# A change to a kernel

A Trainium2 kernel in raw Bass. Each change is traced through the code before it is run; then its result is given, and at the end why.

## The inputs

From the reference program:

~~~python
kernel_name = 'mk_seq_postln_d1_jaxref_r8_86fc22'
~~~

The reference program's inputs, by name, type and shape:

~~~text
L0_attn_x: float32 [16, 256, 128]
L0_attn_wq: float32 [128, 128]
L0_attn_bq: float32 [128]
L0_attn_wk: float32 [128, 128]
L0_attn_bk: float32 [128]
L0_attn_wv: float32 [128, 128]
L0_attn_bv: float32 [128]
L0_attn_wo: float32 [128, 128]
L0_attn_bo: float32 [128]
L0_ffn_Wg: float32 [128, 8]
L0_ffn_W1: float32 [8, 128, 256]
L0_ffn_b1: float32 [8, 256]
L0_ffn_W2: float32 [8, 256, 128]
L0_ffn_b2: float32 [8, 128]
~~~

## The kernel

This version passes the check below. Parts that the changes do not touch are left out, as marked.

~~~python
from contextlib import ExitStack
import numpy as np
import concourse.bass as bass
from concourse import mybir
F32 = mybir.dt.float32
F32R = mybir.dt.float32r
BF16 = mybir.dt.bfloat16
ALU = mybir.AluOpType
ACT = mybir.ActivationFunctionType
AXIS = mybir.AxisListType
P = 128
BATCHES, SEQ, D = 16, 256, 128
HEADS = 16
HD = D // HEADS
TILES = SEQ // P
ROWS = 32
GROUPS = 4
PAIRS = BATCHES // 2
PAIR = 2 * SEQ
SLOT = 32
EXPERTS, HIDDEN = 8, 256
HT = HIDDEN // P
UNITS = EXPERTS * HT
EPS = 1e-5
SCALE = float(1.0 / np.sqrt(np.float32(HD)))
MASKED = -1e30
BANK = 512
FRAME = 288
STEPS = 6
LAG = 8
BY_PAIR = dict(
    load_x=-1520, load_tokens=92, expand=(-190, -179, -167, -156, -145, -134, -122, -111, -100, -89, -77, -66),
    project=(-548, -514, -499, -410), values=-227,
    split_x=-1248, high_qk=(-451, -316), copy_v=-79,
    term=(-529, -497, -401, -364),
    low_x=-675, rotate=(-478, -348), low_qk=(-391, -286), add_bo=502)
BY_BATCH = dict(
    set_max=338, load_w=370,
    attend=(1, 36, 130, 174, 209, 248), turn_max=310, times_v=(676, 690, 726, 769), turn_o=814, turn_attn=857,
    project_o=938, turn_x1=1098, route=1136,
    exponent=(441, 482, 522, 560, 598, 636), copy_max=330, copy_o=795, copy_attn=868, norm1=1037, copy_x1=1118,
    high_w=230,
    take_max=(22, 34, 60, 120, 155, 168, 194, 213, 234, 261, 274, 288), normalise=826, residual1=950, shift1=1015,
    copy_logits=1150, low_w=250,
    cut=(463, 535, 548, 590, 621, 659), root1=1000)
FIRST_BY_ACT = (1, 3, 5, 7, 9, 11)
W_PARTS = 4
W_SPLIT = 2
W_LOAD = (0, 5)
CHUNKS = ((0, 8), (8, 16))
BY_CHUNK = dict(save_scores=380, turn_scores=340, routing_exp=14, copy_scores=360,
                routing=tuple(4 + 16 * k for k in range(18)))
BEGIN = 16 * FRAME + 480
PAIR_FRAME = 512
UNIT = 32
HIDS = 4
PARTS = 4
EXPERT_LAYER = dict(
    load_scores=tuple(UNIT * (4 * k + 8) - PAIR_FRAME for k in range(PARTS)), store=896,
    hidden=tuple(UNIT * i for i in range(UNITS)), add_unit=tuple(UNIT * (i + 3) for i in range(UNITS)), turn_y=704,
    split_x1=288 - PAIR_FRAME, relu=tuple(UNIT * i for i in range(UNITS)),
    hidden_high=tuple(UNIT * (i + 1) for i in range(UNITS)), norm2=832,
    low_x1=320 - PAIR_FRAME, hidden_low=tuple(UNIT * (i + 2) for i in range(UNITS)),
    scale_y=tuple(UNIT * (2 * e + 5) for e in range(EXPERTS)), moments2=768, shift2=820,
    add_y=tuple(UNIT * (2 * e + 6) for e in range(EXPERTS)), root2=800)
def beats(steps, stride, count, begin=0):
    out = {}
    for n in range(count):
        for k, s in enumerate(steps if isinstance(steps, tuple) else (steps,)):
            out.setdefault(begin + n * stride + s, []).append((n, k))
    return out
AT = {name: beats(steps, 2 * FRAME, PAIRS) for name, steps in BY_PAIR.items()}
AT |= {name: beats(steps, FRAME, BATCHES) for name, steps in BY_BATCH.items()}
AT |= {name: beats(steps, PAIR_FRAME, PAIRS, BEGIN) for name, steps in EXPERT_LAYER.items()}
AT["attend"] = beats(BY_BATCH["attend"], FRAME, BATCHES + (LAG + STEPS - 1) // STEPS)
for name, step in BY_CHUNK.items():
    AT[name] = beats(step, (CHUNKS[1][1] - CHUNKS[0][1]) * FRAME, len(CHUNKS),
                     (CHUNKS[0][1] - 1) * FRAME + BY_BATCH["copy_logits"])
FIRST = min(min(at) for at in AT.values())
LAST = max(max(at) for at in AT.values()) + 1
def due(name, beat):
    return AT[name].get(beat, ())
PASSING = ("turn_max", "project", "values", "turn_o", "turn_attn", "project_o", "turn_x1", "route", "turn_scores")
FILL = {}
for _beat in range(FIRST, LAST):
    for _name in PASSING:
        for _n, _k in due(_name, _beat):
            FILL[_name, _n, _k] = len(FILL)
def head_order():
    order = []
    for a in range(2):
        for j in range(4):
            for i in range(2):
                h = 4 * (2 * a + i) + j
                order += [h * HD + d for d in range(HD)]
    return np.array(order)
SCORE_STEPS = ((True, 0, 1), (True, 0, 0), (False, None, 1), (False, None, 0), (True, 1, 1), (True, 1, 0))
assert LAG % STEPS == 2
def wide_slot(h):
    g, j = h // 4, h % 4
    return SCORE_STEPS.index((True, g // 2, j // 2)) * 2 * BANK + j % 2 * BANK + g % 2 * SEQ
def narrow_slot(h):
    g, j = h // 4, h % 4
    return SCORE_STEPS.index((False, None, j // 2)) * 2 * BANK + j % 2 * BANK + g * P
def layer(nc, xT_in, x, wqkv, b4, bv, wo, bo, wg, w1, b1, w2, b2, rope, mask, ident, score_rows, out):
    with ExitStack() as ctx:
        def sb(name, shape, dt=F32):
            return ctx.enter_context(nc.sbuf_tensor(name, shape, dt))
        def banks(name, n):
            return ctx.enter_context(nc.psum_tensor(name, [P, n, BANK], F32))
        def sem(name):
            return ctx.enter_context(nc.semaphore(name))
        NW = 5 * D
        wqkv_high = sb("wqkv_high", [P, NW], F32R)
        wqkv_low = sb("wqkv_low", [P, NW], F32R)
        b4_sb = sb("b4_sb", [P, 4])
        bv_sb = sb("bv_sb", [P, 1])
        wo_sb = sb("wo_sb", [P, D])
        bo_sb = sb("bo_sb", [P, D])
        wg_sb = sb("wg_sb", [P, EXPERTS])
        rope_sb = sb("rope_sb", [P, 2, SEQ])
        mask_bf = sb("mask_bf", [P, P], BF16)
        ident_sb = sb("ident_sb", [P, P])
        ident_bf = sb("ident_bf", [P, P], BF16)
        neg_half = sb("neg_half", [P, 4])
        exp_spare = sb("exp_spare", [P, 1])
        rank = sb("rank", [P, EXPERTS])
        early = sb("early", [P, 8 * PAIR])
        xT = early[:, 0:2 * PAIR].rearrange("p (b q) -> p b q", b=2)
        terms = early[:, 2 * PAIR:6 * PAIR].rearrange("p (w i q) -> p w i q", w=2, i=2)
        rot = early[:, 6 * PAIR:8 * PAIR].rearrange("p (w q) -> p w q", w=2)
        score_all = early[:].rearrange("p (e q) -> p e q", e=EXPERTS)
        x_bo = sb("x_bo", [P, 2, 2 * TILES, D])
        xT_high = sb("xT_high", [P, 2, PAIR], F32R)
        xT_low = sb("xT_low", [P, 2, PAIR], F32R)
        parts = sb("parts", [P, 4, PAIR], F32R)
        spread = sb("spread", [P, 2, 2, GROUPS, PAIR], F32R)
        v_aug = sb("v_aug", [P, 2, 2 * TILES, HEADS * SLOT + 16])
        row_max = sb("row_max", [P, 2, TILES, HEADS])
        wide_max = sb("wide_max", [P, 1])
        neg_max = sb("neg_max", [HEADS, 2, SEQ], F32R)
        probs = sb("probs", [P, 2, STEPS * 2 * BANK])
        oT = sb("oT", [P, 2 * SEQ])
        recip = sb("recip", [P, TILES * HEADS])
        attn = sb("attn", [P, TILES, D])
        attnT = sb("attnT", [P, SEQ])
        z1 = sb("z1", [P, 2, TILES, D])
        stats1 = sb("stats1", [P, TILES, 6])
        mv1 = sb("mv1", [P, 2, TILES, 2])
        var1 = sb("var1", [P, 2, TILES])
        rstd1 = sb("rstd1", [P, 2, TILES])
        shift1 = sb("shift1", [P, 2, TILES])
        x1 = sb("x1", [P, 2, TILES, D])
        x1T = sb("x1T", [P, BATCHES * SEQ])
        CT = (CHUNKS[0][1] - CHUNKS[0][0]) * TILES
        logits = sb("logits", [P, BATCHES * TILES, EXPERTS])
        r_top = sb("r_top", [P, CT])
        r_exp = sb("r_exp", [P, CT, EXPERTS])
        r_a = sb("r_a", [P, CT, EXPERTS])
        r_b = sb("r_b", [P, CT, EXPERTS])
        r_m = sb("r_m", [P, CT])
        r_hot = sb("r_hot", [P, CT, EXPERTS])
        score = sb("score", [P, CT, EXPERTS])
        scoreT = sb("scoreT", [P, 2, P])
        w1_high = sb("w1_high", [P, UNITS, P], F32R)
        w1_low = sb("w1_low", [P, UNITS, P], F32R)
        w2_high = sb("w2_high", [P, UNITS, D], F32R)
        w2_low = sb("w2_low", [P, UNITS, D], F32R)
        b1_sb = sb("b1_sb", [P, UNITS])
        b2_sb = sb("b2_sb", [P, EXPERTS])
        def reuse(base, at, shape, dt=F32):
            n = int(np.prod(shape))
            letters = "abcd"[:len(shape)]
            flat = base[:].bitcast(F32) if base.dtype != F32 else base[:]
            dims = len(flat.shape) - 1
            if dims > 1:
                names = "wxyz"[:dims]
                flat = flat.rearrange(f"p {' '.join(names)} -> p ({' '.join(names)})")
            flat = flat[:, at:at + n]
            if len(shape) > 1:
                sizes = {c: s for c, s in zip(letters[1:], shape[1:])}
                flat = flat.rearrange(f"p ({' '.join(letters)}) -> p {' '.join(letters)}", **sizes)
            return flat if dt == F32 else flat.bitcast(dt)
        x1T_high = [xT_high[:, 0, :], xT_high[:, 1, :]]
        x1T_low = [xT_low[:, 0, :], xT_low[:, 1, :]]
        hid = reuse(probs, 0, (HIDS, PAIR))
        y_scaled = reuse(probs, HIDS * PAIR, (2, PAIR))
        z2T = reuse(probs, HIDS * PAIR + 2 * PAIR, (2, PAIR))
        out_tok = reuse(probs, HIDS * PAIR + 4 * PAIR, (2, 2 * TILES, D))
        hid_high = spread[:, 0, 0]
        hid_low = spread[:, 0, 1]
        stats2 = sb("stats2", [P, 2 * TILES, 6])
        mv2 = sb("mv2", [P, 2 * TILES, 2])
        var2 = sb("var2", [P, 2 * TILES])
        rstd2 = sb("rstd2", [P, 2 * TILES])
        shift2 = sb("shift2", [P, 2 * TILES])
        wqkv_sb = reuse(probs, 0, (NW,))
        mask_sb = reuse(probs, NW, (P,))
        bv_all = reuse(probs, NW + P, (P,))
        w_raw = reuse(x1T, BATCHES * SEQ // 2, (UNITS, P))
        ps_max = banks("ps_max", 3)
        ps_score = banks("ps_score", 2)
        ps_pv = banks("ps_pv", 1)
        ps_pass = banks("ps_pass", 2)
        ps_hid = [ps_max[:, 0, :], ps_max[:, 1, :], ps_max[:, 2, :]]
        ps_y = [ps_score[:, 0, :], ps_score[:, 1, :]]
        wqkv_loaded = sem("wqkv_loaded")
        rope_loaded = sem("rope_loaded")
        mask_loaded = sem("mask_loaded")
        tables_loaded = sem("tables_loaded")
        w_loaded = sem("w_loaded")
        w_high = sem("w_high")
        w_split = sem("w_split")
        wqkv_ready = sem("wqkv_ready")
        neg_half_set = sem("neg_half_set")
        spread_cleared = [sem("spread_cleared0"), sem("spread_cleared1")]
        v_zeroed = sem("v_zeroed")
        v_cleared = sem("v_cleared")
        wqkv_high_ready = sem("wqkv_high_ready")
        setup_act = sem("setup_act")
        setup_dve = sem("setup_dve")
        bo_full = sem("bo_full")
        bo_ready = sem("bo_ready")
        xT_loaded = [sem("xT_loaded0"), sem("xT_loaded1")]
        x_loaded = [sem("x_loaded0"), sem("x_loaded1")]
        x_high_ready = sem("x_high_ready")
        x_low_ready = sem("x_low_ready")
        x_bo_ready = sem("x_bo_ready")
        pass_full = [sem("pass_full0"), sem("pass_full1")]
        pass_read = [sem("pass_read0"), sem("pass_read1")]
        rot_ready = sem("rot_ready")
        high_ready = sem("high_ready")
        low_ready = sem("low_ready")
        spread_set = [[sem(f"spread_set{i}{half}") for half in range(2)] for i in range(2)]
        max_full = [sem("max_full0"), sem("max_full1"), sem("max_full2")]
        max_read = [sem("max_read0"), sem("max_read1"), sem("max_read2")]
        max_set = [sem("max_set0"), sem("max_set1")]
        scores_full = sem("scores_full")
        exp_done = sem("exp_done")
        cut_done = sem("cut_done")
        pv_full = sem("pv_full")
        pv_read = sem("pv_read")
        recip_ready = sem("recip_ready")
        stats_step = sem("stats_step")
        var_ready = sem("var_ready")
        rstd1_ready = sem("rstd1_ready")
        shift1_ready = sem("shift1_ready")
        x1_ready = sem("x1_ready")
        route_step = sem("route_step")
        route_shifted = sem("route_shifted")
        route_last = sem("route_last")
        route_exp = sem("route_exp")
        scored = sem("scored")
        score_saved = sem("score_saved")
        score_loaded = [sem(f"score_loaded{k}") for k in range(PARTS)]
        x1_high_ready = sem("x1_high_ready")
        x1_split = sem("x1_split")
        hid_full = sem("hid_full")
        hid_ready = sem("hid_ready")
        hid_high_ready = sem("hid_high_ready")
        hid_split = sem("hid_split")
        unit_added = sem("unit_added")
        y_scaled_ready = sem("y_scaled_ready")
        y_added = sem("y_added")
        emit_full = sem("emit_full")
        ln2_step = sem("ln2_step")
        var2_ready = sem("var2_ready")
        rstd2_ready = sem("rstd2_ready")
        shift2_ready = sem("shift2_ready")
        out_ready = sem("out_ready")
        stored = [sem("stored0"), sem("stored1")]
        N_TABLES = 16 * 6
        def bank_of(*fill):
            return FILL[fill] % 2
        def filled(eng, *fill):
            eng.wait_ge(pass_full[FILL[fill] % 2], FILL[fill] // 2 + 1)
        def emptied(eng, *fill):
            eng.wait_ge(pass_read[FILL[fill] % 2], FILL[fill] // 2 + 1)
        def block_rows(p, k):
            g, s = k // 3, k % 3
            first, step = ((1, 1), (1, 2), (0, 2))[s]
            src = parts[g * ROWS:(g + 1) * ROWS, first:first + step + 1:step, :]
            return spread[s:P:4, p % 2, :, g, :].bitcast(F32), src.bitcast(F32)
        def max_bank(s, half):
            f = 2 * s + half
            return f % 3, f // 3
        def run(at_beat):
            for beat in range(FIRST, LAST):
                at_beat(beat)
        block = ctx.enter_context(nc.Block())
        @block.sync
        def _(sp):
            def load_x(p):
                i = p % 2
                if p >= 2:
                    sp.wait_ge(x_high_ready, p - 1)
                    sp.wait_ge(x_low_ready, p - 1)
                sp.dma_start(xT[:, i, :], xT_in[p]).then_inc(xT_loaded[i], 16)
            def load_tokens(p):
                i = p % 2
                if p >= 2:
                    emptied(sp, "project_o", 2 * p - 3, 0)
                src = x[2 * p:2 * p + 2].rearrange("a (t p) d -> p (a t) d", p=P)
                sp.dma_start(x_bo[:, i], src).then_inc(x_loaded[i], 16)
            def load_w(k):
                if k == 0:
                    src, dst = w1.rearrange("e d h -> d e h"), w_raw.rearrange("p (e t) q -> p e (t q)", t=HT)
                else:
                    sp.wait_ge(w_split, W_PARTS)
                    src, dst = w2.rearrange("e (t p) d -> p (e t) d", p=P), w_raw
                sp.dma_start(dst, src).then_inc(w_loaded, 16)
            def expand(p, k):
# ... lines 313 to 318 left out
                dst, src = block_rows(p, k)
                sp.dma_start(dst, src).then_inc(spread_set[p % 2][k // 6], 16)
            def set_max(n):
                p = n // 2
                emptied(sp, "turn_max", n, 0)
                for g in range(GROUPS):
                    dst = spread[ROWS - 1:P:ROWS, p % 2, 0, g, n % 2 * SEQ:(n % 2 + 1) * SEQ]
                    sp.dma_start(dst.bitcast(F32), neg_max[4 * g:4 * g + 4, n % 2, :].bitcast(F32)
                                 ).then_inc(max_set[n % 2], 16)
            def save_scores(c):
                sp.wait_ge(scored, c + 1)
                emptied(sp, "turn_scores", c, 0)
                lo, hi = CHUNKS[c]
                tiles = (hi - lo) * TILES
                dst = score_rows[:, lo * SEQ:hi * SEQ].rearrange("e (t q) -> t e q", q=P)
                for t in range(tiles):
                    sp.dma_start(dst[t], scoreT[t * EXPERTS:(t + 1) * EXPERTS, c, :]).then_inc(score_saved, 16)
# ... lines 336 to 340 left out
                rows = slice(k * EXPERTS // PARTS, (k + 1) * EXPERTS // PARTS)
                src = score_rows[rows, p * PAIR:(p + 1) * PAIR]
                sp.dma_start(score_all[:, rows, :], src.partition_broadcast(P)).then_inc(score_loaded[k], 16)
            def store(p):
                sp.wait_ge(out_ready, (p + 1) * 2 * TILES)
                dst = out[2 * p:2 * p + 2].rearrange("a (t p) d -> p (a t) d", p=P)
                sp.dma_start(dst, out_tok[:, p % 2]).then_inc(stored[p % 2], 16)
            load_x(0)
            sp.dma_start(wqkv_sb, wqkv).then_inc(wqkv_loaded, 16)
            sp.dma_start(b4_sb[:], b4).then_inc(rope_loaded, 16)
            sp.dma_start(rope_sb[:], rope).then_inc(rope_loaded, 16)
            sp.dma_start(ident_sb[:], ident).then_inc(mask_loaded, 16)
            sp.dma_start(mask_sb, mask).then_inc(mask_loaded, 16)
            sp.dma_start(bv_sb[:], bv).then_inc(tables_loaded, 16)
            sp.dma_start(wo_sb[:], wo).then_inc(tables_loaded, 16)
            sp.dma_start(bo_sb[:], bo.partition_broadcast(P)).then_inc(tables_loaded, 16)
            sp.dma_start(wg_sb[:], wg).then_inc(tables_loaded, 16)
            sp.dma_start(b1_sb[:], b1).then_inc(tables_loaded, 16)
            sp.dma_start(b2_sb[:], b2).then_inc(tables_loaded, 16)
            def at_beat(beat):
                for p, _ in due("load_x", beat):
                    if p:
                        load_x(p)
                for n, _ in due("load_w", beat):
                    if n in W_LOAD:
                        load_w(W_LOAD.index(n))
                for p, k in due("expand", beat):
                    if p or k not in FIRST_BY_ACT:
                        expand(p, k)
                for n, _ in due("set_max", beat):
                    set_max(n)
                for p, _ in due("load_tokens", beat):
                    load_tokens(p)
                for c, _ in due("save_scores", beat):
                    save_scores(c)
                for p, k in due("load_scores", beat):
                    load_scores(p, k)
                for p, _ in due("store", beat):
                    store(p)
            run(at_beat)
            for i in range(2):
                sp.wait_ge(stored[i], 16 * PAIRS // 2)
        @block.tensor
        def _(pe):
            def fill(*name):
                f = FILL[name]
                if f >= 2:
                    pe.wait_ge(pass_read[f % 2], f // 2)
                return ps_pass[:, f % 2, :], pass_full[f % 2]
            def turn(dst, src, n=P):
                return pe.transpose(dst, src, ident_sb[:n, :n])
            def products(dst, w_high, w_low, rows_high, rows_low, start, stop):
                pe.matmul(dst, w_high, rows_high, start=start, stop=False)
                pe.matmul(dst, w_low, rows_high, start=False, stop=False)
                return pe.matmul(dst, w_high, rows_low, start=False, stop=stop)
            def project(p, k):
                i = p % 2
                bank, full = fill("project", p, k)
                if k == 0:
                    pe.wait_ge(x_low_ready, p + 1)
                    if p == 0:
                        pe.wait_ge(wqkv_ready, 1)
                cols = slice(k * D, (k + 1) * D)
                products(bank, wqkv_high[:, cols], wqkv_low[:, cols], xT_high[:, i, :], xT_low[:, i, :],
                         True, True).then_inc(full, 1)
            def values(p):
                i = p % 2
                bank, full = fill("values", p, 0)
                pe.wait_ge(x_low_ready, p + 1)
                for t in range(2 * TILES):
                    toks = slice(t * P, (t + 1) * P)
                    dst = bank[:, t * D:(t + 1) * D]
                    pe.matmul(dst, xT_high[:, i, toks], wqkv_high[:, 4 * D:], start=True, stop=False)
                    pe.matmul(dst, xT_high[:, i, toks], wqkv_low[:, 4 * D:], start=False, stop=False)
                    last = pe.matmul(dst, xT_low[:, i, toks], wqkv_high[:, 4 * D:], start=False, stop=True)
                last.then_inc(full, 1)
            def attend(s):
                n, m = s // STEPS, s % STEPS
                wide = m < 4
                maxima = n < BATCHES
                work = []
                if maxima:
                    if s == 0:
                        pe.wait_ge(setup_act, 1)
                        pe.wait_ge(setup_dve, 1)
                        pe.matmul(ps_pv[:, 0, 0:D], bv_all, wo_sb[:], start=True, stop=True).then_inc(bo_full, 1)
                    if m in (0, 2) and n % 2 == 0:
                        pe.wait_ge(spread_set[n // 2 % 2][m // 2], 6 * 16 * (n // 4 + 1))
                    for half in range(2):
                        bank, before = max_bank(s, half)
                        if before:
                            pe.wait_ge(max_read[bank], before)
                        dst = ps_max[:, bank, :].rearrange("p (g q) -> p g q", q=SEQ if wide else P)
                        count = 2 if wide else 4
                        if wide:
                            dst = dst[:, :, P:]
                        pe.matmul(dst, ident_bf[:], mask_bf[:].unsqueeze(1).to_broadcast([P, count, P]),
                                  start=True, stop=False, skip_group_check=True)
                ns, ms = (s - LAG) // STEPS, (s - LAG) % STEPS
                score = s >= LAG
                if score:
                    if ms == 0:
                        pe.wait_ge(max_set[ns % 2], GROUPS * 16 * (ns // 2 + 1))
                    if s > LAG:
                        pe.wait_ge(exp_done, s - LAG)
                for i in range(2 if wide else 4):
                    for half in range(2):
                        if maxima:
                            c0 = n % 2 * SEQ
                            bank, before = max_bank(s, half)
                            j = 2 * (m % 2) + half if wide else 2 * (m - 4) + half
                            g = m // 2 * 2 + i if wide else i
                            rows = slice(j * ROWS, j * ROWS + ROWS - 1)
                            qs = slice(c0 + P, c0 + SEQ) if wide else slice(c0, c0 + P)
                            keys = slice(c0, c0 + SEQ) if wide else slice(c0, c0 + P)
                            width = SEQ if wide else P
                            mm = pe.matmul(ps_max[:, bank, i * width:(i + 1) * width],
                                           spread[rows, n // 2 % 2, 0, g, qs], spread[rows, n // 2 % 2, 1, g, keys],
                                           start=False, stop=True, skip_group_check=True)
                            if i == (1 if wide else 3):
                                mm.then_inc(max_full[bank], 1)
                    if score:
                        last = scores(ns, ms, i)
                if score:
                    last.then_inc(scores_full, 1)
            def scores(n, step, i):
                wide, pair, side = SCORE_STEPS[step]
                c0 = n % 2 * SEQ
                for half in range(2):
                    j = 2 * side + half
                    g = 2 * pair + i if wide else i
                    rows = slice(j * ROWS, (j + 1) * ROWS)
                    keys = slice(c0, c0 + P) if wide else slice(c0 + P, c0 + SEQ)
                    qs = slice(c0, c0 + SEQ) if wide else slice(c0 + P, c0 + SEQ)
                    width = SEQ if wide else P
                    last = pe.matmul(ps_score[:, half, i * width:(i + 1) * width],
                                     spread[rows, n // 2 % 2, 1, g, keys], spread[rows, n // 2 % 2, 0, g, qs],
                                     start=True, stop=True)
                return last
            def turn_max(n):
                bank, full = fill("turn_max", n, 0)
                b, before = max_bank(n * STEPS + STEPS - 1, 1)
                pe.wait_ge(max_read[b], before + 1)
                for t in range(TILES):
                    last = turn(bank[0:HEADS, t * P:(t + 1) * P], row_max[:, n % 2, t, :])
                last.then_inc(full, 1)
            def times_v(n, big):
                if n == 0 and big == 0:
                    pe.wait_ge(bo_ready, 1)
                if big == 0:
                    pe.wait_ge(cut_done, STEPS * (n + 1))
# ... lines 492 to 496 left out
                for part in range(2):
                    for j in range(4):
# ... lines 499 to 501 left out
                        if part == 0:
                            at = wide_slot(h)
                            rows, dst = probs[:, n % 2, at:at + SEQ], ps_pv[j * ROWS:(j + 1) * ROWS, 0, a * SEQ:(a + 1) * SEQ]
                        else:
                            at = narrow_slot(h)
                            rows, dst = probs[:, n % 2, at:at + P], ps_pv[j * ROWS:(j + 1) * ROWS, 0, a * SEQ + P:(a + 1) * SEQ]
                        last = pe.matmul(dst, v, rows, start=(i == 0 and part == 0), stop=(i == 1 and part == 1),
                                         skip_group_check=True)
                if big == 3:
                    last.then_inc(pv_full, 1)
            def turn_o(n):
                bank, full = fill("turn_o", n, 0)
                pe.wait_ge(pv_read, n + 1)
                for t in range(TILES):
                    for a in range(2):
                        last = turn(bank[:, (2 * t + a) * P:(2 * t + a + 1) * P], oT[:, a * SEQ + t * P:a * SEQ + (t + 1) * P])
                last.then_inc(full, 1)
            def turn_attn(n):
                emptied(pe, "turn_o", n, 0)
                bank, full = fill("turn_attn", n, 0)
                for t in range(TILES):
                    last = turn(bank[:, t * P:(t + 1) * P], attn[:, t, :])
                last.then_inc(full, 1)
            def project_o(n):
                emptied(pe, "turn_attn", n, 0)
                bank, full = fill("project_o", n, 0)
                for t in range(TILES):
                    last = pe.matmul(bank[:, t * P:(t + 1) * P], attnT[:, t * P:(t + 1) * P], wo_sb[:], start=True, stop=True)
                last.then_inc(full, 1)
            def turn_x1(n):
                bank, full = fill("turn_x1", n, 0)
                pe.wait_ge(x1_ready, (n + 1) * TILES)
                for t in range(TILES):
                    last = turn(bank[:, t * P:(t + 1) * P], x1[:, n % 2, t, :])
                last.then_inc(full, 1)
            def route(n):
                emptied(pe, "turn_x1", n, 0)
                bank, full = fill("route", n, 0)
                for t in range(TILES):
                    toks = slice(n * SEQ + t * P, n * SEQ + (t + 1) * P)
                    last = pe.matmul(bank[:, t * EXPERTS:(t + 1) * EXPERTS], x1T[:, toks], wg_sb[:], start=True, stop=True)
                last.then_inc(full, 1)
            def turn_scores(c):
                bank, full = fill("turn_scores", c, 0)
                pe.wait_ge(scored, c + 1)
                turn(bank[:, 0:P], score[:].rearrange("p t e -> p (t e)")).then_inc(full, 1)
            def hidden(p, i):
                u = p * UNITS + i
                if i == 0:
                    pe.wait_ge(x1_split, p + 1)
                    if p == 0:
                        pe.wait_ge(w_split, 2 * W_PARTS)
                        for half in range(2):
                            b, before = max_bank(BATCHES * STEPS - 1, half)
                            pe.wait_ge(max_read[b], before + 1)
                        b, before = max_bank(BATCHES * STEPS - 2, 1)
                        pe.wait_ge(max_read[b], before + 1)
                if u >= 3:
                    pe.wait_ge(hid_ready, u - 2)
                products(ps_hid[u % 3], w1_high[:, i, :], w1_low[:, i, :], x1T_high[p % 2], x1T_low[p % 2],
                         True, True).then_inc(hid_full, 1)
            def add_unit(p, i):
                e = p * EXPERTS + i // HT
                pe.wait_ge(hid_split, p * UNITS + i + 1)
                if p == 0 and i == 0:
                    pe.wait_ge(exp_done, BATCHES * STEPS)
                if i % HT == 0 and e >= 2:
                    pe.wait_ge(y_scaled_ready, e - 1)
                products(ps_y[e % 2], w2_high[:, i, :], w2_low[:, i, :], hid_high[:, i % HIDS, :],
                         hid_low[:, i % HIDS, :], i % HT == 0, i % HT == HT - 1).then_inc(unit_added, 1)
            def turn_y(p):
                pe.wait_ge(y_added, (p + 1) * EXPERTS)
                if p == 0:
                    pe.wait_ge(pv_read, BATCHES)
                else:
                    pe.wait_ge(out_ready, p * 2 * TILES)
                for t in range(2 * TILES):
                    last = turn(ps_pv[:, 0, t * P:(t + 1) * P], z2T[:, p % 2, t * P:(t + 1) * P])
                last.then_inc(emit_full, 1)
            def at_beat(beat):
                for n, m in due("attend", beat):
                    if n * STEPS + m < BATCHES * STEPS + LAG:
                        attend(n * STEPS + m)
                for n, _ in due("turn_max", beat):
                    turn_max(n)
                for p, k in due("project", beat):
                    project(p, k)
                for p, _ in due("values", beat):
                    values(p)
                for n, k in due("times_v", beat):
                    times_v(n, k)
                for n, _ in due("turn_o", beat):
                    turn_o(n)
                for n, _ in due("turn_attn", beat):
                    turn_attn(n)
                for n, _ in due("project_o", beat):
                    project_o(n)
                for n, _ in due("turn_x1", beat):
                    turn_x1(n)
                for n, _ in due("route", beat):
                    route(n)
                for c, _ in due("turn_scores", beat):
                    turn_scores(c)
                for p, i in due("hidden", beat):
                    hidden(p, i)
                for p, i in due("add_unit", beat):
                    add_unit(p, i)
                for p, _ in due("turn_y", beat):
                    turn_y(p)
            run(at_beat)
        @block.scalar
        def _(act):
            def copy_pass(dst, n, fill, scale=1.0):
                filled(act, *fill)
                bank = bank_of(*fill)
                return act.activation(dst, ps_pass[0:dst.shape[0], bank, 0:n], ACT.Copy, scale=scale
                                      ).then_inc(pass_read[bank], 1)
            def split_x(p):
                i = p % 2
                act.wait_ge(xT_loaded[i], 16 * (p // 2 + 1))
                if p >= 2:
                    filled(act, "values", p - 2, 0)
                    filled(act, "project", p - 2, 3)
                act.activation(xT_high[:, i, :], xT[:, i, :], ACT.Copy).then_inc(x_high_ready, 1)
            def high_qk(p, w):
                i = p % 2
                act.wait_ge(rot_ready, 2 * p + w + 1)
                if p:
                    for half in range(2):
                        act.wait_ge(spread_set[1 - i][half], 6 * 16 * ((p - 1) // 2 + 1))
                act.activation(parts[:, 1 + w, :], rot[:, w, :], ACT.Copy).then_inc(high_ready, 1)
            def copy_v(p):
                filled(act, "values", p, 0)
                if p >= 2:
                    act.wait_ge(pv_full, 2 * p - 2)
# ... lines 637 to 642 left out
            def copy_max(n):
                if n >= 2:
                    act.wait_ge(max_set[n % 2], GROUPS * 16 * (n // 2))
                copy_pass(neg_max[:, n % 2, :], SEQ, ("turn_max", n, 0), scale=-1.0)
# ... lines 647 to 655 left out
            def copy_o(n):
                act.wait_ge(pv_full, n + 1)
                if n:
                    filled(act, "turn_o", n - 1, 0)
                act.activation(oT[:], ps_pv[:, 0, :], ACT.Copy).then_inc(pv_read, 1)
            def copy_attn(n):
                if n:
                    filled(act, "project_o", n - 1, 0)
                copy_pass(attnT[:], SEQ, ("turn_attn", n, 0))
            def norm1(n):
                act.wait_ge(shift1_ready, n + 1)
                if n >= 2:
                    filled(act, "turn_x1", n - 2, 0)
                for t in range(TILES):
                    act.activation(x1[:, n % 2, t, :], z1[:, n % 2, t, :], ACT.Identity, bias=shift1[:, n % 2, t:t + 1],
                                   scale=rstd1[:, n % 2, t:t + 1]).then_inc(x1_ready, 1)
            def copy_x1(n):
                if n == BATCHES // 2:
                    act.wait_ge(w_split, 2 * W_PARTS)
                copy_pass(x1T[:, n * SEQ:(n + 1) * SEQ], SEQ, ("turn_x1", n, 0))
            def routing_exp(c):
                act.wait_ge(route_shifted, c + 1)
                act.activation(r_exp[:], r_a[:], ACT.Exp).then_inc(route_exp, 1)
            def copy_scores(c):
                copy_pass(scoreT[:, c, :], P, ("turn_scores", c, 0))
            def expand_first():
                act.wait_ge(low_ready, 2)
                act.wait_ge(spread_cleared[0], 2)
                for k in FIRST_BY_ACT:
                    dst, src = block_rows(0, k)
                    act.dma_start(dst, src).then_inc(spread_set[0][k // 6], 16)
            def setup_mask():
                act.wait_ge(mask_loaded, 32)
                act.activation(ident_bf[:], ident_sb[:], ACT.Copy)
                act.activation(mask_bf[:], mask_sb, ACT.Copy).then_inc(setup_act, 1)
            def high_w(k):
                part = slice(k % W_PARTS * UNITS // W_PARTS, (k % W_PARTS + 1) * UNITS // W_PARTS)
                act.wait_ge(w_loaded, 16 * (k // W_PARTS + 1))
                act.activation((w1_high, w2_high)[k // W_PARTS][:, part, :], w_raw[:, part, :], ACT.Copy).then_inc(w_high, 1)
            def split_x1(p):
                if p >= 2:
                    act.wait_ge(hid_full, (p - 1) * UNITS)
                emptied(act, "turn_x1", 2 * p + 1, 0)
                act.activation(x1T_high[p % 2], x1T[:, p * PAIR:(p + 1) * PAIR], ACT.Copy).then_inc(x1_high_ready, 1)
# ... lines 700 to 707 left out
            def hidden_high(p, i):
                u = p * UNITS + i
                act.wait_ge(hid_ready, u + 1)
                if u >= HIDS:
                    act.wait_ge(unit_added, u - HIDS + 1)
                act.activation(hid_high[:, u % HIDS, :], hid[:, u % HIDS, :], ACT.Copy).then_inc(hid_high_ready, 1)
            def norm2(p):
                act.wait_ge(shift2_ready, p + 1)
                if p >= 2:
                    act.wait_ge(stored[p % 2], 16 * (p // 2))
                for t in range(2 * TILES):
                    act.activation(out_tok[:, p % 2, t, :], ps_pv[:, 0, t * P:(t + 1) * P], ACT.Identity,
                                   bias=shift2[:, t:t + 1], scale=rstd2[:, t:t + 1]).then_inc(out_ready, 1)
            act.wait_ge(neg_half_set, 1)
# ... lines 722 to 724 left out
            def at_beat(beat):
                for n, m in due("exponent", beat):
                    exponent(n * STEPS + m)
                for p, _ in due("split_x", beat):
                    split_x(p)
                    if p == 0:
                        setup_mask()
                for p, w in due("high_qk", beat):
                    high_qk(p, w)
                    if p == 0 and w == 1:
                        expand_first()
                for n, _ in due("high_w", beat):
                    if 0 <= n - W_SPLIT < 2 * W_PARTS:
                        high_w(n - W_SPLIT)
                for p, _ in due("copy_v", beat):
                    copy_v(p)
                for n, _ in due("copy_max", beat):
                    copy_max(n)
                for n, _ in due("copy_o", beat):
                    copy_o(n)
                for n, _ in due("copy_attn", beat):
                    copy_attn(n)
                for n, _ in due("norm1", beat):
                    norm1(n)
                for n, _ in due("copy_x1", beat):
                    copy_x1(n)
                for c, _ in due("routing_exp", beat):
                    routing_exp(c)
                for c, _ in due("copy_scores", beat):
                    copy_scores(c)
                for p, _ in due("split_x1", beat):
                    split_x1(p)
                for p, i in due("relu", beat):
                    relu(p, i)
                for p, i in due("hidden_high", beat):
                    hidden_high(p, i)
                for p, _ in due("norm2", beat):
                    norm2(p)
            run(at_beat)
        @block.vector
        def _(dve):
            def term(p, k):
# ... lines 767 to 771 left out
                dve.scalar_tensor_tensor(
                    out=terms[:, w, i, :].rearrange("p (b q) -> p b q", b=2),
                    in0=ps_pass[:, bank, :].rearrange("p (b q) -> p b q", b=2), scalar=b4_sb[:, k:k + 1],
                    in1=rope_sb[:, i, :].unsqueeze(1).to_broadcast([P, 2, SEQ]), op0=ALU.add, op1=ALU.mult,
                ).then_inc(pass_read[bank], 1)
            def take_max(s, half):
# ... lines 778 to 790 left out
            def normalise(n):
# ... lines 792 to 798 left out
                dve.tensor_tensor(attn[:].rearrange("p t (h d) -> p (t h) d", d=HD), o[:, :, 0:HD],
                                  recip[:].unsqueeze(2).to_broadcast([P, TILES * HEADS, HD]), ALU.mult
                                  ).then_inc(pass_read[bank], 1)
            def residual1(n):
# ... lines 803 to 820 left out
            def shift(n):
                dve.wait_ge(rstd1_ready, n + 1)
                c = n % 2
                dve.scalar_tensor_tensor(out=shift1[:, c, :], in0=mv1[:, c, :, 0], scalar=-1.0, in1=rstd1[:, c, :],
                                         op0=ALU.mult, op1=ALU.mult).then_inc(shift1_ready, 1)
            def copy_logits(n):
                filled(dve, "route", n, 0)
                bank = bank_of("route", n, 0)
                dve.tensor_copy(logits[:, n * TILES:(n + 1) * TILES, :].rearrange("p t e -> p (t e)"),
                                ps_pass[:, bank, 0:TILES * EXPERTS]).then_inc(pass_read[bank], 1)
            def routing(c, k):
                lo, hi = CHUNKS[c]
                rows = logits[:, lo * TILES:hi * TILES, :]
                shape = [P, CT, EXPERTS]
                ranks = rank[:].unsqueeze(1).to_broadcast(shape)
                def done(step):
                    dve.wait_ge(route_step, c * 11 + step)
                def spread_over(v):
                    return v[:].unsqueeze(2).to_broadcast(shape)
                if k == 0:
                    emptied(dve, "route", hi - 1, 0)
# ... lines 842 to 894 left out
            def low_x1(p):
                dve.wait_ge(x1_high_ready, p + 1)
                dve.tensor_tensor(x1T_low[p % 2], x1T[:, p * PAIR:(p + 1) * PAIR], x1T_high[p % 2].bitcast(F32),
                                  ALU.subtract).then_inc(x1_split, 1)
            def hidden_low(p, i):
                u = p * UNITS + i
                dve.wait_ge(hid_high_ready, u + 1)
                dve.tensor_tensor(hid_low[:, u % HIDS, :], hid[:, u % HIDS, :],
                                  hid_high[:, u % HIDS, :].bitcast(F32), ALU.subtract).then_inc(hid_split, 1)
# ... lines 904 to 914 left out
            def moments2(p):
# ... lines 916 to 918 left out
                for t in range(2 * TILES):
                    dve.bn_stats(stats2[:, t, :], ps_pv[:, 0, t * P:(t + 1) * P]).then_inc(ln2_step, 1)
                for t in range(2 * TILES):
                    dve.wait_ge(ln2_step, p * 4 * TILES + t + 1)
# ... lines 923 to 925 left out
            def shift_2(p):
                dve.wait_ge(rstd2_ready, p + 1)
                dve.scalar_tensor_tensor(out=shift2[:], in0=mv2[:, :, 0], scalar=-1.0, in1=rstd2[:], op0=ALU.mult,
                                         op1=ALU.mult).then_inc(shift2_ready, 1)
            def rotate_first(w):
                emptied(dve, "project", 0, 2 * w)
                emptied(dve, "project", 0, 2 * w + 1)
                dve.tensor_tensor(rot[:, w, :], terms[:, w, 0, :], terms[:, w, 1, :], ALU.add).then_inc(rot_ready, 1)
            def low_first():
                for w in range(2):
                    dve.wait_ge(high_ready, w + 1)
                    dve.tensor_tensor(parts[:, 3 * w, :], rot[:, w, :], parts[:, 1 + w, :].bitcast(F32),
                                      ALU.subtract).then_inc(low_ready, 1)
            def add_bv():
                dve.wait_ge(tables_loaded, N_TABLES)
                dve.tensor_copy(bv_all, bv_sb[:].to_broadcast([P, P])).then_inc(setup_dve, 1)
                dve.wait_ge(bo_full, 1)
                dve.tensor_tensor(bo_sb[:], bo_sb[:], ps_pv[:, 0, 0:D], ALU.add).then_inc(bo_ready, 1)
            def low_w(k):
                part = slice(k % W_PARTS * UNITS // W_PARTS, (k % W_PARTS + 1) * UNITS // W_PARTS)
                dve.wait_ge(w_high, k + 1)
                dve.tensor_tensor((w1_low, w2_low)[k // W_PARTS][:, part, :], w_raw[:, part, :],
                                  (w1_high, w2_high)[k // W_PARTS][:, part, :].bitcast(F32), ALU.subtract).then_inc(w_split, 1)
# ... lines 949 to 953 left out
            def at_beat(beat):
                for n, f in due("take_max", beat):
                    take_max(n * STEPS + f // 2, f % 2)
                for p, k in due("term", beat):
                    term(p, k)
                    if p == 0 and k % 2:
                        rotate_first(k // 2)
                    if p == 0 and k == 3:
                        low_first()
                        add_bv()
                for n, _ in due("low_w", beat):
                    if 0 <= n - W_SPLIT < 2 * W_PARTS:
                        low_w(n - W_SPLIT)
                for n, _ in due("normalise", beat):
                    normalise(n)
                for n, _ in due("residual1", beat):
                    residual1(n)
                for n, _ in due("shift1", beat):
                    shift(n)
                for n, _ in due("copy_logits", beat):
                    copy_logits(n)
                for c, k in due("routing", beat):
                    routing(c, k)
                for p, _ in due("low_x1", beat):
                    low_x1(p)
                for p, i in due("hidden_low", beat):
                    hidden_low(p, i)
                for p, _ in due("moments2", beat):
                    moments2(p)
                for p, _ in due("shift2", beat):
                    shift_2(p)
                for p, e in due("scale_y", beat):
                    scale_y(p, e)
            run(at_beat)
        @block.gpsimd
        def _(pool):
            def low_x(p):
                i = p % 2
                pool.wait_ge(x_high_ready, p + 1)
                pool.tensor_tensor(xT_low[:, i, :], xT[:, i, :], xT_high[:, i, :].bitcast(F32), ALU.subtract
                                   ).then_inc(x_low_ready, 1)
            def add_bo(p):
                i = p % 2
                pool.wait_ge(x_loaded[i], 16 * (p // 2 + 1))
                if p == 0:
                    pool.wait_ge(bo_ready, 1)
                pool.tensor_tensor(x_bo[:, i], x_bo[:, i], bo_sb[:].unsqueeze(1).to_broadcast([P, 2 * TILES, D]),
                                   ALU.add).then_inc(x_bo_ready, 1)
            def rotate(p, w):
                emptied(pool, "project", p, 2 * w)
                emptied(pool, "project", p, 2 * w + 1)
                if p:
                    pool.wait_ge(high_ready, 2 * (p - 1) + w + 1)
                pool.tensor_tensor(rot[:, w, :], terms[:, w, 0, :], terms[:, w, 1, :], ALU.add).then_inc(rot_ready, 1)
            def low_qk(p, w):
                pool.wait_ge(high_ready, 2 * p + w + 1)
                pool.tensor_tensor(parts[:, 3 * w, :], rot[:, w, :], parts[:, 1 + w, :].bitcast(F32),
                                   ALU.subtract).then_inc(low_ready, 1)
            def cut(s):
                n, m = s // STEPS, s % STEPS
                pool.wait_ge(exp_done, s + 1)
                wide = SCORE_STEPS[m][0]
                part = probs[:, n % 2, m * 2 * BANK:(m + 1) * 2 * BANK]
                part = part.rearrange("p (h q) -> p h q", q=SEQ if wide else P)[:, :, 0:P]
                pool.affine_select(out=part, in_=part, compare_op=ALU.is_ge, fill=0.0, base=0,
                                   pattern=[[0, 4 if wide else 8], [1, P]], channel_multiplier=-1).then_inc(cut_done, 1)
            def root1(n):
                c = n % 2
                pool.wait_ge(var_ready, n + 1)
                if n >= 2:
                    pool.wait_ge(x1_ready, (n - 1) * TILES)
                pool.tensor_tensor(rstd1[:, c, :], var1[:, c, :], neg_half[:, 0:TILES], ALU.pow).then_inc(rstd1_ready, 1)
            def add_y(p, e):
                n = p * EXPERTS + e
                pool.wait_ge(y_scaled_ready, n + 1)
                if e == 0 and p >= 2:
                    pool.wait_ge(emit_full, p - 1)
                if n:
                    pool.wait_ge(y_added, n)
                before = x1T[:, p * PAIR:(p + 1) * PAIR] if e == 0 else z2T[:, p % 2, :]
                pool.tensor_tensor(z2T[:, p % 2, :], before, y_scaled[:, n % 2, :], ALU.add).then_inc(y_added, 1)
            def root2(p):
                pool.wait_ge(var2_ready, p + 1)
                if p:
                    pool.wait_ge(out_ready, p * 2 * TILES)
                pool.tensor_tensor(rstd2[:], var2[:], neg_half[:], ALU.pow).then_inc(rstd2_ready, 1)
            def clear(i):
                if i:
                    pool.memset(spread[:, i, 0].bitcast(F32), 0.0).then_inc(spread_cleared[i], 1)
                    pool.memset(spread[:, i, 1].bitcast(F32), 1.0).then_inc(spread_cleared[i], 1)
                pool.memset(v_aug[:, i], 0.0).then_inc(v_zeroed, 1)
                pool.wait_ge(v_zeroed, i + 1)
                heads = v_aug[:, i, :, 0:HEADS * SLOT].rearrange("p t (h s) -> p t h s", s=SLOT)
                pool.memset(heads[:, :, :, 16 + HD], 1.0).then_inc(v_cleared, 1)
            pool.memset(neg_half[:], -0.5).then_inc(neg_half_set, 1)
            pool.iota(rank[:], pattern=[[-1, EXPERTS]], base=EXPERTS, channel_multiplier=0,
                      allow_small_or_imprecise_dtypes=True)
            def at_beat(beat):
                for n, m in due("cut", beat):
                    cut(n * STEPS + m)
                for p, _ in due("low_x", beat):
                    low_x(p)
                    if p == 0:
                        clear(0)
                        clear(1)
                for p, w in due("rotate", beat):
                    if p:
                        rotate(p, w)
                for p, w in due("low_qk", beat):
                    if p:
                        low_qk(p, w)
                for p, _ in due("add_bo", beat):
                    add_bo(p)
                for n, _ in due("root1", beat):
                    root1(n)
                for p, e in due("add_y", beat):
                    add_y(p, e)
                for p, _ in due("root2", beat):
                    root2(p)
            run(at_beat)
def kernel(**inputs):
    import concourse.bacc as bacc
    from concourse.bass_utils import run_bass_kernel_spmd
    f32 = np.float32
    inv_freq = (f32(1.0) / f32(10000.0) ** (np.arange(0, HD, 2, dtype=f32) / f32(HD))).astype(f32)
    angle = np.arange(SEQ, dtype=f32)[:, None] * inv_freq[None, :]
    cos = np.repeat(np.cos(angle), 2, axis=1)
    sin = np.repeat(np.sin(angle), 2, axis=1)
    sin[:, 0::2] *= -1
    rope = np.stack([np.tile(cos.T, (HEADS, 1)), np.tile(sin.T, (HEADS, 1))], axis=1)
    mask = np.where(np.arange(P)[None, :] > np.arange(P)[:, None], f32(MASKED), f32(0))
    x = np.asarray(inputs["L0_attn_x"])
    swap = np.arange(D).reshape(-1, 2)[:, ::-1].reshape(-1)
    wq, wk, wv, wo = (np.asarray(inputs[f"L0_attn_w{c}"]) for c in "qkvo")
    bq, bk, bv, bo = (np.asarray(inputs[f"L0_attn_b{c}"]) for c in "qkvo")
    order = head_order()
    arrays = {
        "xT": x.reshape(PAIRS, PAIR, D).transpose(0, 2, 1),
        "x": x,
        "wqkv": np.concatenate([wq, wq[:, swap], wk, wk[:, swap], wv], axis=1),
        "b4": np.stack([bq, bq[swap], bk, bk[swap]], axis=1),
        "bv": bv[order][:, None],
        "wo": wo[order],
        "bo": bo,
        "wg": inputs["L0_ffn_Wg"],
        "w1": inputs["L0_ffn_W1"],
        "b1": np.asarray(inputs["L0_ffn_b1"]).reshape(UNITS, P).T,
        "w2": inputs["L0_ffn_W2"],
        "b2": np.asarray(inputs["L0_ffn_b2"]).T,
        "rope": rope,
# ... lines 1104 to 1109 left out
    for name, a in arrays.items():
        a = np.ascontiguousarray(a)
        feeds[f"in_{name}"] = a
        args.append(nc.dram_tensor(f"in_{name}", a.shape, mybir.dt.from_np(a.dtype), kind="ExternalInput").ap())
    out = nc.dram_tensor("out", (BATCHES, SEQ, D), F32, kind="ExternalOutput").ap()
    score_rows = nc.dram_tensor("score_rows", (EXPERTS, BATCHES * SEQ), F32, kind="Internal").ap()
# ... lines 1116 to 1119 left out
~~~

## The check

Each version is built for the chip and then run in the instruction-level simulator with its race detector on. The run must end, and the outputs must be finite and agree with the reference within bounds. A version can fail by a data race, a semaphore race, a deadlock, NaN or inf, wrong values, a read of memory that it has not written, or a refusal by the build. The simulator fills memory that was never written with NaN and refuses most reads of bytes that still belong to an earlier tile.

## Change 1, to the kernel above

~~~diff
--- before.py
+++ after.py
@@ -44,6 +44,9 @@
     copy_logits=1150, low_w=250,
     cut=(463, 535, 548, 590, 621, 659), root1=1000)
 FIRST_BY_ACT = (1, 3, 5, 7, 9, 11)
+WARM_FIRST = 13
+WARM_MAXIMA = 18
+WARM_STEPS = (1, 1, 1, 1, 1, 1, 1, 1, 1, 1, 1, 1)
 W_PARTS = 4
 W_SPLIT = 2
 W_LOAD = (0, 5)
@@ -124,6 +127,7 @@
         ident_bf = sb("ident_bf", [P, P], BF16)
         neg_half = sb("neg_half", [P, 4])
         exp_spare = sb("exp_spare", [P, 1])
+        blank = sb("blank", [P, P], BF16)
         rank = sb("rank", [P, EXPERTS])
         early = sb("early", [P, 8 * PAIR])
         xT = early[:, 0:2 * PAIR].rearrange("p (b q) -> p b q", b=2)
@@ -213,6 +217,7 @@
         w_split = sem("w_split")
         wqkv_ready = sem("wqkv_ready")
         neg_half_set = sem("neg_half_set")
+        blank_set = sem("blank_set")
         spread_cleared = [sem("spread_cleared0"), sem("spread_cleared1")]
         v_zeroed = sem("v_zeroed")
         v_cleared = sem("v_cleared")
@@ -393,6 +398,10 @@
                 pe.matmul(dst, w_high, rows_high, start=start, stop=False)
                 pe.matmul(dst, w_low, rows_high, start=False, stop=False)
                 return pe.matmul(dst, w_high, rows_low, start=False, stop=stop)
+            def warm(count):
+                for _ in range(count):
+                    pe.matmul(ps_pv[:, 0, :], blank[:], blank[:].unsqueeze(1).to_broadcast([P, 4, P]),
+                              start=True, stop=True)
             def project(p, k):
                 i = p % 2
                 bank, full = fill("project", p, k)
@@ -424,8 +433,12 @@
                         pe.wait_ge(setup_act, 1)
                         pe.wait_ge(setup_dve, 1)
                         pe.matmul(ps_pv[:, 0, 0:D], bv_all, wo_sb[:], start=True, stop=True).then_inc(bo_full, 1)
+                        pe.wait_ge(bo_ready, 1)
+                        warm(WARM_MAXIMA)
                     if m in (0, 2) and n % 2 == 0:
                         pe.wait_ge(spread_set[n // 2 % 2][m // 2], 6 * 16 * (n // 4 + 1))
+                    if s < len(WARM_STEPS):
+                        warm(WARM_STEPS[s])
                     for half in range(2):
                         bank, before = max_bank(s, half)
                         if before:
@@ -578,6 +591,8 @@
                 for t in range(2 * TILES):
                     last = turn(ps_pv[:, 0, t * P:(t + 1) * P], z2T[:, p % 2, t * P:(t + 1) * P])
                 last.then_inc(emit_full, 1)
+            pe.wait_ge(blank_set, 1)
+            warm(WARM_FIRST)
             def at_beat(beat):
                 for n, m in due("attend", beat):
                     if n * STEPS + m < BATCHES * STEPS + LAG:
@@ -1045,6 +1060,7 @@
                 pool.wait_ge(v_zeroed, i + 1)
                 heads = v_aug[:, i, :, 0:HEADS * SLOT].rearrange("p t (h s) -> p t h s", s=SLOT)
                 pool.memset(heads[:, :, :, 16 + HD], 1.0).then_inc(v_cleared, 1)
+            pool.memset(blank[:], 0.0).then_inc(blank_set, 1)
             pool.memset(neg_half[:], -0.5).then_inc(neg_half_set, 1)
             pool.iota(rank[:], pattern=[[-1, EXPERTS]], base=EXPERTS, channel_multiplier=0,
                       allow_small_or_imprecise_dtypes=True)
~~~

### Trace

1. The diff, hunk by hunk.
   - Constants `WARM_FIRST = 13`, `WARM_MAXIMA = 18`, and `WARM_STEPS`, twelve ones.
   - New SBUF tensor `blank`, `[P, P]` BF16.
   - New semaphore `blank_set`.
   - New PE helper `warm(count)`: matmuls of `blank` by `blank` broadcast to `[P, 4, P]`, into the whole bank `ps_pv[:, 0, :]`.
   - `attend(0)`: after the `bo_full` matmul, a wait on `bo_ready` and `warm(18)`.
   - `attend(s)` for s in 0..11: one `warm` after the spread wait and before the mask matmuls.
   - PE start: wait on `blank_set`, then `warm(13)`.
   - Pool start: `pool.memset(blank[:], 0.0)` with an increment of `blank_set`.

2. SBUF space, per partition. The tables from `wqkv_high` to `rank` take 5120+16+4+512+512+32+2048+256+512+256+16+4+32 = 9320. `early` brings 25704, `x_bo` 29800, the two xT splits 37992, `parts` 46184, `spread` 78952, `v_aug` 95848, `row_max` and `wide_max` 96108, `neg_max` 98156, `probs` 147308. `oT`, `recip`, `attn`, `attnT` reach 151532. `z1` and its statistics reach 153708, `x1` 155756, `x1T` 172140, `logits` 173164. The routing buffers with `score` reach 175852 and `scoreT` 176876. The four expert weight arrays reach 209644, the biases 209740, and the LN2 buffers 209916. `blank` adds 128 × 2 = 256, giving 210172. The Trainium skill puts the usable space at about 208 KiB = 212992 bytes. About 2.8 KB remains, more than rounding of the few small tensors would take.

3. Is `blank` defined before PE reads it? Its writer is `pool.memset(blank[:], 0.0).then_inc(blank_set, 1)`, Pool's first printed instruction, with no wait in front. Its first reader is `warm(13)`, behind `pe.wait_ge(blank_set, 1)`. The increment belongs to the memset, so it signals completion. There is one increment and one wait, value 1, and no clear. All later warms follow on PE after that wait, and nothing rewrites `blank`. The products are 0 × 0, so finite.

4. Operands of the new matmul. The stationary operand is `[128, 128]` bf16. The moving operand is 4 × 128 = 512 columns with a zero step in the middle dim. The output is 512 fp32 = 2048 bytes, exactly one bank, starting at column 0. The mask matmul already takes the same broadcast form, with `count` 4 for narrow steps. One difference: the mask output is a 3-D view `(g q)`, whereas here the output is 2-D `[128, 512]` beside a 3-D moving operand. The element counts agree at 512, and the instruction streams elements in order. No printed line shows a builder demand for equal ranks. The data written is uniform zero, so order within the bank cannot matter. This leaves a small unresolved build doubt rather than a demonstrated refusal.

5. Does the first warm race with anything in `ps_pv`? Thirteen matmuls precede all beats. The next `ps_pv` access is the `bv_all` matmul in `attend(0)`, on PE too; the skill states that MATMULs start and complete in program order. That matmul has `start=True`, so it overwrites columns 0..127 with the bias product and does not add to what the warms left. DVE reads only after `bo_full`, whose increment rides on that matmul. The 13 warms are complete by then.

6. Does `warm(18)` in `attend(0)` overwrite the bias product before DVE reads it, or collide with that read? The reader is `dve.tensor_tensor(bo_sb[:], bo_sb[:], ps_pv[:, 0, 0:D], ALU.add).then_inc(bo_ready, 1)`. PE waits `bo_ready` 1 before `warm(18)`, and the increment comes with the read's completion. The added wait orders both the bytes and the bank.

7. Can that wait deadlock? DVE's `add_bv` runs after `term(0, 3)` and `low_first`: it waits `tables_loaded`, increments `setup_dve`, waits `bo_full`, adds, and increments `bo_ready`. PE waits `setup_act` and `setup_dve`, issues the matmul that raises `bo_full`, and only then waits `bo_ready`. Everything DVE needs from PE at that point (the four `project(0, k)` fills, beats -548 to -410) is ahead of `attend(0)` on PE at beat 1. `setup_act` comes from `setup_mask`, after `split_x(0)`, long before any wait on attention. Table loads are on SP's queue ahead of its beat loop. Between the two sides no wait points back.

8. Other engines while PE is held: `spread_set` for pair 0 comes from SP and Activation DMAs behind `low_ready`, raised by DVE in `low_first`, before `add_bv`. Pool waits `bo_ready` in `add_bo(0)`, which DVE reaches independently of the new wait. The old wait in `times_v(0, 0)` for `bo_ready` 1 stays true; `bo_ready` only ever reaches 1.

9. The per-step warms against the PV product. `attend` beats for n=0 are 1, 36, 130, 174, 209, 248; for n=1 they are 289, 324, 418, 462, 497, 536. So s=11 lies at beat 536. The first `times_v` is at 676, and PE emits beats in order, so all twelve precede it. s=12 at beat 577 fails `s < len(WARM_STEPS)`. Readers of `ps_pv` after the bias read: `copy_o(0)` waits `pv_full` 1, raised by `times_v(0, 3)`; `norm2` and `moments2` belong to the expert layer. Thus no printed reader can overlap a warm.

10. Accumulation state left behind. Each warm has `start=True, stop=True`, clearing and then setting the bits of the bank. `times_v` has `start=(i == 0 and part == 0)` for each quadrant j and half a; its first matmul clears the bank's bits in that quadrant. The narrow part for i=0 writes inside columns the wide part has just set (`a * SEQ + P` on), adding as intended. The second half's clear comes after the first half's sums are complete. Zeros from a warm never enter a sum. The lines computing `i`, `a` and `v` are left out; the printed destinations carry the argument.

11. Could a warm interrupt an open group? At step s the warm sits before the two mask matmuls with `stop=False`, in `ps_max`, a different bank. Those groups close within `attend` before the next warm. Score groups close one by one in `ps_score`. Fill groups in `ps_pass` close in their functions. `ps_max` holds three banks, `ps_score` two, `ps_pv` one, `ps_pass` two: eight, no aliasing.

12. Timing shift: longer PE work changes no semaphore count, since warms carry no increment. `max_read`, `exp_done` and `scores_full` totals are untouched. One semaphore is added to roughly a hundred declared, below the 256 on the core, of which some are reserved.

13. Weighing. The riskiest new access is `warm(18)` overwriting the bank from which DVE takes the bias; `pe.wait_ge(bo_ready, 1)` orders it. The step warms are closed by program order before `times_v(0)` and its `start`. The remaining doubt is the 2-D output beside a 3-D moving operand. The forecast is a pass.

Verdict before the run: it passes the check (chance of passing: 92 in 100).

### Result

The version passed the check.

## Why change 1 passed

A near version failed with a semaphore race:

~~~text
SemaphoreRace: PE (I-471) waits for semaphore $133 spread_set00 >= 32, which can be met by SP (I-70) (incremented it to 16), Activation (I-4379) (incremented it to 32) and also by SP (I-72) (incremented it to 80), Activation (I-4381) (incremented it to 96): on hardware the wait may pass after either.
~~~

From that version to this one:

~~~diff
--- before.py
+++ after.py
@@ -46,5 +46,5 @@
 FIRST_BY_ACT = (1, 3, 5, 7, 9, 11)
 WARM_FIRST = 13
-WARM_MAXIMA = (6, 5, 4)
+WARM_MAXIMA = 18
 WARM_STEPS = (1, 1, 1, 1, 1, 1, 1, 1, 1, 1, 1, 1)
 W_PARTS = 4
@@ -435,8 +435,5 @@
                         pe.matmul(ps_pv[:, 0, 0:D], bv_all, wo_sb[:], start=True, stop=True).then_inc(bo_full, 1)
                         pe.wait_ge(bo_ready, 1)
-                        for k, count in enumerate(WARM_MAXIMA):
-                            if k:
-                                pe.wait_ge(spread_set[0][0], 32 * k)
-                            warm(count)
+                        warm(WARM_MAXIMA)
                     if m in (0, 2) and n % 2 == 0:
                         pe.wait_ge(spread_set[n // 2 % 2][m // 2], 6 * 16 * (n // 4 + 1))
~~~

The warms are harmless where nothing else holds `ps_pv`. The tightest place is `warm(WARM_MAXIMA)` in `attend(0)`: it overwrites the bank from which DVE takes the bias product, and `pe.wait_ge(bo_ready, 1)` just above it puts that read first. The twelve step warms, s = 0 to 11, come before the first `times_v`, whose `start` resets the bank.

The near version kept that wait but ran 15 warms instead of 18, as 6, 5 and 4, with `pe.wait_ge(spread_set[0][0], 32 * k)` between them, so PE waited for 32 and then 64. The `spread_set[0][0]` count is fed by six DMAs of 16: k = 0, 2, 4 from SP and k = 1, 3, 5 from Activation (`FIRST_BY_ACT`). The message shows the wait for 32 met by SP (I-70) with Activation (I-4379), or with SP (I-72) and Activation (I-4381) counted instead. Here a partial count therefore names no particular DMAs.

The passing version waits only for `6 * 16 * (n // 4 + 1)`, 96 for the first pair, which needs all six DMAs. The rule comes from the message; the Trainium skill likewise says an intermediate value of a DMA semaphore does not tell which bytes have landed.

On a chip. No chip run of this version is shown, and a pass in the simulator leaves that open.

The trace in hindsight. The forecast was right. Steps 6 and 9 decided it: the `bo_ready` wait orders the overwrite after DVE's read, and the step warms end at beat 536, before `times_v` at 676. Step 3's single increment and wait on `blank_set` also holds.

Step 12 said "One semaphore is added to roughly a hundred declared"; the printed code declares 82 before the change, so that figure is too high, but the total is still below the 256 on the core, of which some are reserved, and no wait on a shared count was added; the near version's fault was such a wait.

Step 4 left the 2-D output beside a 3-D moving operand open; the pass settles that the build accepts it. Step 10 rested partly on left-out lines for `i`, `a` and `v`, and step 8 on `expand`, whose waits are not printed. Recounted, step 2's total of 210172 bytes stands.

To carry over. When a change adds a wait on a semaphore fed by DMAs from two queues, check that each increment its value does not count is ordered after the wait or after the increments it counts; otherwise a partial count can be met by different DMAs. When filler matmuls overwrite a live PSUM bank, find the wait that follows its last reader.
